# A change to a kernel

A Trainium2 kernel in raw Bass. Each change is traced through the code before it is run; then its result is given, and at the end why.

## The inputs

From the reference program:

~~~python
kernel_name = 'mk_decoder_postln_d2_seqx_r8_7eb2ee'
~~~

The reference program's inputs, by name, type and shape:

~~~text
x: float32 [8, 128, 256]
ctx_2048: float32 [8, 128, 256]
mask_Bx1xSxS_fk0: float32 [8, 1, 128, 128]
L0_attn_w_qkv: float32 [3072, 256]
L0_attn_w_out: float32 [256, 2048]
L0_attn_q_norm_w: float32 [64]
L0_attn_k_norm_w: float32 [64]
L0_xattn_Wq: float32 [256, 256]
L0_xattn_Wk: float32 [256, 256]
L0_xattn_Wv: float32 [256, 256]
L0_xattn_Wo: float32 [256, 256]
L0_xattn_gate: float32 [1, 32, 1, 1]
L0_ffn_gate_w: float32 [16, 256]
L0_ffn_w_gate: float32 [16, 176, 256]
L0_ffn_w_up: float32 [16, 176, 256]
L0_ffn_w_down: float32 [16, 256, 176]
L1_attn_W_qkv: float32 [768, 256]
L1_attn_b_qkv: float32 [768]
L1_attn_W_out: float32 [256, 256]
L1_attn_b_out: float32 [256]
L1_xattn_Wq: float32 [256, 256]
L1_xattn_bq: float32 [256]
L1_xattn_Wkv: float32 [256, 512]
L1_xattn_bkv: float32 [512]
L1_xattn_Wp: float32 [256, 256]
L1_xattn_bp: float32 [256]
L1_ffn_gate_w: float32 [256, 768]
L1_ffn_up_w: float32 [256, 768]
L1_ffn_down_w: float32 [768, 256]
L1_ffn_gate_scale: float32 [768]
L1_ffn_up_scale: float32 [768]
L1_ffn_down_scale: float32 [256]
~~~

## The kernel

This version passes the check below. Parts that the changes do not touch are left out, as marked.

~~~python
from contextlib import ExitStack
import numpy as np
import concourse.bass as bass
from concourse import mybir
F32 = mybir.dt.float32
BF16 = mybir.dt.bfloat16
FP8 = mybir.dt.float8e4
U32 = mybir.dt.uint32
I16 = mybir.dt.int16
FP16 = mybir.dt.float16
ALU = mybir.AluOpType
ACT = mybir.ActivationFunctionType
X = mybir.AxisListType.X
REDUCE_ABSMAX = bass.bass_isa.ReduceOp.absmax
P = 128
TILES = 8
D = 256
KD = D // P
# ... lines 19 to 27 left out
STK = 64
# ... lines 29 to 34 left out
HB0 = [sum(HB[:j]) for j in range(len(HB))]
RING = 16 * P
XB = 3
# ... lines 38 to 44 stand in the diff
    def __init__(self, keys):
        self.at = {key: n for n, key in enumerate(keys)}
        self.count = len(keys)
        assert len(self.at) == self.count
    def done(self, tile, key):
        return self.at[key] + 1
MIXED = [("x", 0), ("a", 0), ("x", 1), ("a", 1), ("x", 2), ("a", 2), ("x", 3), ("a", 3), ("x", 4), ("x", 5), ("x", 6),
         ("x", 7)]
LAST = TILES - 1
# ... lines 54 to 61 left out
AFTER = {0: [("x1",)], 1: [("qkx",)], 2: [("vx",)], 3: [("k",), ("qk",)],
         4: [("h", 0)], 5: [("q0",), ("d", 0)], 6: [("q1",), ("h", 1)], 7: [("kT",), ("d", 1)],
         8: [("q2",), ("h", 2), ("qT", 0)], 9: [("d", 2)], 10: [("q3",), ("h", 3), ("qT", 1)], 11: [("d", 3)],
# ... lines 65 to 69 left out
PROJ = ["k", "q0", "q1", "q2", "q3", "v"]
OWN, NEXT_BUT_ONE = ("h", "d"), ("k", "q0", "q1", "q2", "q3", "v", "kT", "qT", "r", "s")
def mixed(b):
    return b < LAST
def beside_expert(b, e, table):
    return [(what, *j) for what, *j in table.get(e, [])
# ... lines 76 to 81 left out
OPENING_PROJECTIONS = [("k", 0), ("q0", 0), ("v", 0), ("q1", 0), ("ck", 0), ("cv", 0), ("q2", 0), ("q3", 0), ("k", 1),
                       ("q0", 1), ("q1", 1), ("k2", 0), ("v2", 0), ("q2", 1), ("qkx", 0), ("q3", 1), ("vx", 0),
# ... lines 84 to 136 left out
GROUPS0 = [group for b in range(-1, TILES) for group in phase(b)]
G0 = Order(GROUPS0)
LANES, XINS = 2, 3
# ... lines 140 to 146 stand in the diff
X5_TURN, X5_FIRST, X5_REST, X5_SECOND, X5_LAST = 0, 1, 3, 4, 6
SCALE2, BIAS5 = 8, 2
HT = TILES // 2
# ... lines 150 to 156 stand in the diff
        keys += [("p", None if s is None else G1 * s + g) for g in (2, 3)] + [("qk1", p)]
# ... lines 158 to 164 stand in the diff
    keys += [("down", t) for t in range(HT)]
    return [(key, n) for key, n in keys if n is not None]
# ... lines 167 to 174 stand in the diff
    return 4 * (4 * (g // 4) + i) + g % 4
def head1(g, i):
    return 4 * i + g
# ... lines 178 to 180 left out
    at, end = e * F, (e + 1) * F
    edges = [at] + [n for n in range(RING, EF, RING) if at < n < end] + [end]
    return list(zip(edges[:-1], edges[1:]))
class Layer:
    def __init__(self, sem, name, transposes, projections):
        self.t, self.p = transposes, projections
        self.proj = sem(f"proj{name}")
# ... lines 188 to 193 left out
        self.shifted = sem(f"shifted{name}")
# ... lines 195 to 197 left out
class Norms:
    def __init__(self, sem, name, res, stats, mean_var, rstd):
# ... lines 200 to 202 left out
        self.x_ready = sem(f"x_ready{name}")
class Lane:
    def __init__(self, sem, i, xinT, qk_pad, qkT, v_wide, att, attT, x4T, q2, stack, max2, x6):
# ... lines 206 to 208 left out
        self.att, self.attT, self.x4T, self.q2, self.stack, self.max2 = att, attT, x4T, q2, stack, max2
        self.x6 = x6
        self.stored = sem(f"stored_lane{i}")
def decoder(nc, a, mid, keys_dram, values_dram, out, debug=6):
    ctx = ExitStack()
    with ctx:
# ... lines 215 to 232 left out
            def take(self, *dims, dt=F32):
                n = int(np.prod(dims)) // (1 if dt is F32 else 2)
                v = self.ap[:, self.at:self.at + n]
                self.at += n
                if dt is not F32:
                    v = v.bitcast(dt)
                if len(dims) == 1:
                    return v
                names = "abc"[:len(dims)]
                return v.rearrange(f"p ({' '.join(names)}) -> p {' '.join(names)}",
                                   **{c: d for c, d in zip(names[:-1], dims)})
        over = Region(w_qkv0[:].rearrange("p a b -> p (a b)"))
        w_qkv1 = over.take(KD, 3 * D)
        w_out1 = over.take(KD, D)
        w_q2 = over.take(KD, D)
        w_p2 = over.take(KD, D)
        b_qkv1 = over.take(3 * D)
        b_out1, b_q2, b_p2, s_down1 = (over.take(D) for _ in range(4))
# ... lines 251 to 267 left out
        x4s = over.take(TILES, D)
        stackTs = over.take(TILES, 8 * P, dt=BF16)
        q2ss = over.take(TILES, 4, H1)
        rest = over
        ident = sb("ident", [P, P])
        ident_b = sb("ident_b", [P, P], BF16)
# ... lines 274 to 287 left out
        kf, kq, r1, r2 = (over.take(D) for _ in range(4))
# ... lines 289 to 333 left out
        att = sb("att", [P, D])
        attT = sb("attT", [P, KD, P])
# ... lines 336 to 343 left out
        stack = big[:, 1536:1536 + H1 * STK // 2].bitcast(BF16).rearrange("p (h d) -> p h d", h=H1)
        ps_s = ps("ps_s", [P, 2, 512])
        ps_o = ps("ps_o", [P, 2, 512])
        ps_t = ps("ps_t", [P, 2, 512])
        ps_p = ps("ps_p", [P, 2, 512])
        def score_bank(at):
            if at < KV0:
                return ps_s[:, at % 2, :]
            return (ps_p if at // 2 % 2 else ps_s)[:, at % 2, :]
        ps_e = [ps_s[:, 0, :], ps_s[:, 1, :], ps_o[:, 1, :]]
        ps_d = ps_o[:, 0, :]
        def sliding_bank(t, g):
            return ps_o[:, 1 if t else g % 2, :]
        def out0_bank(t):
            return ps_o[:, 1, 0:D] if t else ps_s[:, 0, 0:D]
        def q_place(t, j):
            return (second_q if t == 1 else big)[:, 512 * j:512 * (j + 1)]
# ... lines 361 to 369 stand in the diff
            return hT[:, k % 6, :] if k < HB0[6] else probsT[:, 0, (k - HB0[6]) * P:(k - HB0[6] + 1) * P]
        def hT_batch(j):
            k = HB0[j] % 6
# ... lines 373 to 414 left out
        L0, L1 = Layer(sem, "0", T0, P0), Layer(sem, "1", T1, P1)
        N0 = Norms(sem, "0", res, stats, mean_var, rstd)
        taken1 = sem("taken1")
        q2_ready = sem("q2_ready")
# ... lines 419 to 421 left out
        exp2 = sem("exp2")
# ... lines 423 to 454 left out
        lanes = [
            Lane(sem, 0, xinT=xinT[:], qk_pad=pads(big[:, 0:2 * H1 * PAD]), qkT=bigT[:, 0:8, :],
                 v_wide=rest.take(nv1), att=att[:], attT=attT[:], x4T=xaT[:], q2=rest.take(D), stack=stack,
                 max2=rest.take(2, H1), x6=xc[:]),
            Lane(sem, 1, xinT=outs.take(KD, P), qk_pad=pads(v_all[:, 0:2 * H1 * PAD]),
                 qkT=bigT[:, 8:16, :], v_wide=rest.take(nv1), att=dups.take(D), attT=dups.take(KD, P),
                 x4T=outs.take(KD, P), q2=rest.take(D), stack=stack_of(keys.take(H1 * STK // 2)),
# ... lines 462 to 470 left out
        swapped += [free.take(8 * P, dt=BF16) for _ in range(5, TILES)]
        tts, gs = squares, probs[:, 0:2, :]
        N4, N5, N6 = (Norms(sem, f"_{n}", *zip(*((r, rest.take(6), rest.take(2), rest.take(1)) for r in pair)))
                      for n, pair in ((4, (res[:], dups.take(D))), (5, (xa[:], dups.take(D))),
                                      (6, (free.take(D), free.take(D)))))
        assert nv1 >= (H1 - 1) * (HD1 + 1) + WIDE
        for used in (rest, freed, outs, keys, dups, free, *homes):
            assert used.at <= used.ap.shape[-1]
        xins = [xin[:], flat(ctxT[:]), xin2]
        ld_mid = [sem(f"ld_mid{i}") for i in range(XINS)]
        def lane_of(t):
            return lanes[t % LANES]
# ... lines 483 to 500 left out
        def _(sp):
# ... lines 502 to 515 left out
            sp.wait_ge(L0.proj, P0.done(0, ("q3", 0)))
# ... lines 517 to 534 left out
            for b in range(-1, TILES):
# ... lines 536 to 542 left out
                if m < TILES:
                    sp.wait_ge(N0.x_ready, NORMS0.done(0, ("x1", n)))
                    sp.dma_start(xin[:], a["x"][m]).then_inc(ld_xin, 16)
                if n == LAST:
# ... lines 547 to 549 left out
                    for t, src in ((w_qkv1, two("wT_qkv1")), (b_qkv1, row("L1_attn_b_qkv", 3 * D)),
                                   (w_out1, two("wT_out1")), (w_q2, two("L1_xattn_Wq")), (w_p2, two("L1_xattn_Wp")),
                                   (b_out1, row("L1_attn_b_out", D)), (b_q2, row("L1_xattn_bq", D)),
# ... lines 553 to 565 left out
                if m + 1 < TILES:
                    sp.wait_ge(L0.proj, P0.done(0, ("v", m)))
# ... lines 568 to 575 left out
                if 0 <= b < LAST:
                    sp.wait_ge(N0.x_ready, NORMS0.done(0, ("x3", b)))
                    sp.dma_start(mid[b], xc[:]).then_inc(mid_stored, 16)
            def load_mid(t):
                sp.dma_start(xins[t % XINS], mid[t]).then_inc(ld_mid[t % XINS], 16)
# ... lines 581 to 586 left out
            sp.wait_ge(N0.x_ready, TILES * 3)
# ... lines 588 to 599 left out
            for t in range(XINS, TILES):
                sp.wait_ge(N4.x_ready, t - XINS + 1)
                load_mid(t)
            def swap_halves(t):
                sp.wait_ge(L1.trans_taken, L1.t.done(0, ("qs", t)))
                sp.dma_start(swapped[t][STK:P], stackTs[0:STK, t]).then_inc(ld_swapped[t], 16)
                sp.dma_start(swapped[t][0:STK], stackTs[STK:P, t]).then_inc(ld_swapped[t], 16)
            sp.wait_ge(L1.proj, L1.p.done(0, ("v1", LAST)))
            for t in range(3):
# ... lines 609 to 619 stand in the diff
                        sp.wait_ge(out2, t * (H1 - 1) + h + 1)
                    else:
                        sp.wait_ge(L1.proj, L1.p.done(0, ("av", t)))
                sp.dma_start(n2T[:, u % TURNS].rearrange("p (a b) -> p a b", a=TILES), n2[:, u % TURNS].bitcast(BF16),
                             transpose=True).then_inc(turned2[u % TURNS], 16)
            for lane in lanes:
                sp.sem_inc(lane.stored, 16)
            for t in range(TILES):
                sp.wait_ge(N6.x_ready, t + 1)
                sp.dma_start(out[t], lane_of(t).x6).then_inc(lane_of(t).stored, 16)
            for lane in lanes:
                sp.wait_ge(lane.stored, 16 * TILES // LANES + 16)
        @block.gpsimd
        def _(pool):
# ... lines 634 to 660 left out
                    nc.gpsimd.partition_all_reduce(v_recip, v_scale[:], P, REDUCE_ABSMAX).then_inc(c_amax, 1)
                power(("x3", b))
            def power1(N, t):
# ... lines 664 to 670 stand in the diff
                nc.gpsimd.tensor_tensor(att2(n), att2(n), v_scale[:], ALU.mult).then_inc(heads_2, 1)
            def bias5(n):
                pool.wait_ge(N4.x_ready, n + 1)
                pool.wait_ge(L1.trans_taken, L1.t.done(0, ("x4", n)))
                nc.gpsimd.tensor_tensor(x4s[:, n], x4s[:, n], b_p2, ALU.add).then_inc(biased5, 1)
            for u in range(TILES * H1):
                t, h = u // H1, u % H1
                q2s, max2 = q2ss[:, t], lane_of(t).max2
# ... lines 679 to 684 stand in the diff
                    scale2(t - 1)
                if 1 <= t <= LAST and h == AGGR5:
                    power1(N5, t - 1)
            scale2(LAST)
            power1(N5, LAST)
            for t in range(TILES):
                power1(N6, t)
        @block.scalar
        def _(act):
# ... lines 694 to 701 left out
            def evac(L, key, dst, n=512):
                act.wait_ge(L.trans, L.t.done(0, key))
                src = ps_t[:, L.t.at[key] % 2, 0:n]
                nc.scalar.activation(dst, src.bitcast(BF16) if dst.dtype == BF16 else src, ACT.Copy)\
                    .then_inc(L.trans_taken, 1)
            def sums_evac(b, n):
# ... lines 708 to 710 left out
                nc.scalar.activation(oT[:, n % 2, :], ps_o[:, 0, :], ACT.Copy).then_inc(oT_ready, 1)
# ... lines 712 to 719 left out
            def heads_phase(b):
                groups, sets = phase(b), set_steps(b)
                for s in range(len(groups) + 2):
# ... lines 723 to 734 left out
                    if s < len(groups):
                        at = G0.at[groups[s]]
                        act.wait_ge(L0.shifted, at + 1)
# ... lines 738 to 741 left out
            def square(t, c):
                key = (PROJ[c], t)
                act.wait_ge(L0.proj, P0.done(0, key))
                if t or c >= 2:
                    act.wait_ge(msq, t * 5 + c - 1)
                nc.scalar.activation(squares[:, (t * 5 + c) % 2, :], ps_p[:, P0.at[key] % 2, :], ACT.Square)\
# ... lines 748 to 763 left out
            def exp_pair(pair):
                for g in (2 * pair, 2 * pair + 1):
                    act.wait_ge(L0.shifted, g + 1)
# ... lines 767 to 774 left out
            def beside_experts(b):
# ... lines 776 to 779 left out
                evac(L0, ("ox", b), flat(attT[:]), D)
# ... lines 781 to 784 left out
                nc.scalar.activation(router[:, 1, 0:E], ps_p[:, P0.at["logits", b] % 2, 0:E], ACT.Exp,
# ... lines 786 to 853 left out
            def turned(key, n, dst, w=512):
                evac(L1, (key, n), dst if len(dst.shape) == 2 else flat(dst), w)
            def exps(s, pair):
                for G in (G1 * s + 2 * pair, G1 * s + 2 * pair + 1):
                    act.wait_ge(L1.shifted, G + 1)
                    nc.scalar.activation(probs[:, G % 4, :], probs[:, G % 4, :], ACT.Exp, scale=HD1 ** -0.5)\
                        .then_inc(L1.exped, 1)
            def probs_turned(s, pair):
                for G in (G1 * s + 2 * pair, G1 * s + 2 * pair + 1):
                    if G >= 2:
                        act.wait_ge(L1.summed, G - 1)
                    turned("p", G, probsT[:, G % 2, :])
            for i in range(STEPS_A):
                p, s, q, r = at_a(i)
                if p is not None:
                    turned("x3", p, lane_of(p).xinT, D)
                if q is not None:
                    turned("o1", q, lane_of(q).attT, D)
                if r is not None:
                    turned("qs", r, stackTs[:, r])
# ... lines 874 to 876 left out
                if q is not None:
                    turned("x4", q, lane_of(q).x4T, D)
                if s is not None:
                    exps(s, 1)
                if p is not None:
                    turned("qk0", p, lane_of(p).qkT[:, 0:4, :])
                if s is not None:
                    probs_turned(s, 1)
                if p is not None:
                    turned("qk1", p, lane_of(p).qkT[:, 4:8, :])
            def oq_take(n):
                act.wait_ge(oq_turned, n + 1)
                nc.scalar.activation(flat(lane_of(n).attT), tile_bank(n), ACT.Copy).then_inc(oq_taken, 1)
            def x5_first(n):
                act.wait_ge(x5_turned, n + 1)
                nc.scalar.activation(x5p[:, 0, :, n * P:(n + 1) * P], turned_tile(n), ACT.Copy).then_inc(first5, 1)
# ... lines 893 to 900 stand in the diff
                q2s = q2ss[:, t]
                nc.scalar.activation(n2[:, u % TURNS], flat(shared_scores(u)[:]),
                                     ACT.Exp, scale=q2s[:, 0, h:h + 1], bias=lane_of(t).max2[:, 1, h:h + 1],
                                     accum_out=q2s[:, 3, h:h + 1]).then_inc(exp2, 1)
# ... lines 905 to 930 left out
        def _(dve):
# ... lines 932 to 939 left out
            step(nc.vector.tensor_copy(ident_b[:], ident[:]))
# ... lines 941 to 957 left out
            def bank(L, key, w=512):
                return ps_p[:, L.p.at[key] % 2, 0:w]
            def norm_start(key, src, psum=None):
# ... lines 961 to 964 left out
                else:
                    ready, taken, at = L0.proj, L0.proj_taken, P0.done(0, key)
                dve.wait_ge(ready, at)
                nc.vector.tensor_tensor(res, bank(L0, key, D) if psum is None else psum, src[:], ALU.add)\
# ... lines 969 to 975 left out
            def norm_end(norm, dst):
                dve.wait_ge(N0.rstd_ready, NORMS0.done(0, norm))
                nc.vector.tensor_scalar(dst[:], N0.res[:], N0.mean_var[:, 0:1], N0.rstd[:], ALU.subtract, ALU.mult)\
                    .then_inc(N0.x_ready, 1)
# ... lines 980 to 986 left out
            def group_step(groups, s):
# ... lines 988 to 990 left out
                if now:
# ... lines 992 to 994 left out
                    if is_masked(now):
                        if at >= 4:
                            dve.wait_ge(L0.trans, T0.done(0, ("p", *GROUPS0[at - 4])))
                        nc.vector.tensor_tensor(p, scores_of(at), mask_in[:].unsqueeze(1).broadcast_to([P, GH, P]),
                                                ALU.add).then_inc(L0.masked, 1)
                if ahead:
# ... lines 1001 to 1005 left out
                    nc.vector.tensor_tensor(q, q if is_masked(ahead) else scores_of(last),
                                            row_max[:, last % 4, :].unsqueeze(2).broadcast_to([P, GH, P]),
                                            ALU.subtract).then_inc(L0.shifted, 1)
# ... lines 1009 to 1054 left out
            def take(key, dst, n):
                dve.wait_ge(L0.proj, P0.done(0, key))
                nc.vector.tensor_copy(dst, heads(bank(L0, key, n * dst.shape[-1]), n)).then_inc(L0.proj_taken, 1)
# ... lines 1058 to 1093 left out
            def rotate_x(n):
                hh = HDX // 2
                dve.wait_ge(L0.proj, P0.done(0, ("qkx", n)))
                if not n:
                    dve.wait_ge(normed, 5 + 4)
                src = bank(L0, ("qkx", n)).rearrange("p (s h d) -> p s h d", s=2, h=HX)
                t1 = ropes[:, 0, :].rearrange("p (s h d) -> p s h d", s=2, h=HX)
                t2 = ropes[:, 1, :].rearrange("p (s h d) -> p s h d", s=2, h=HX)
                for s in range(2):
                    nc.vector.tensor_tensor(t1[:, s], src[:, s], rope_x[:, 0, s, :].unsqueeze(1)
                                            .broadcast_to([P, HX, HDX]), ALU.mult)
                    nc.vector.tensor_tensor(t2[:, s, :, 0:hh], src[:, s, :, hh:HDX], rope_x[:, 1, s, 0:hh].unsqueeze(1)
                                            .broadcast_to([P, HX, hh]), ALU.mult)
                    ins = nc.vector.tensor_tensor(t2[:, s, :, hh:HDX], src[:, s, :, 0:hh], rope_x[:, 1, s, hh:HDX]
                                                  .unsqueeze(1).broadcast_to([P, HX, hh]), ALU.mult)
# ... lines 1109 to 1112 left out
            def context_bias(n, what):
                dve.wait_ge(ld_kv2, 16 * 2)
                if what == "kf":
                    dve.wait_ge(L0.proj, P0.done(0, ("k2", n)))
                    nc.vector.tensor_tensor(kf, bank(L0, ("k2", n), D), b_kv2[:, 0:D], ALU.add)\
                        .then_inc(L0.proj_taken, 1)
                else:
                    dve.wait_ge(L0.proj, P0.done(0, ("v2", n)))
                    dve.wait_ge(values_stored, n * 16 + 16)
                    nc.vector.tensor_tensor(value_tile, bank(L0, ("v2", n), D), b_kv2[:, D:2 * D], ALU.add)\
                        .then_inc(L0.proj_taken, 1)
            def route(b):
                dve.wait_ge(L0.proj, P0.done(0, ("logits", b)))
                lg = bank(L0, ("logits", b), E)
# ... lines 1127 to 1140 left out
            def per_head(i):
                return key_scale[:, i, :].unsqueeze(2).broadcast_to([P, H1, HD1])
# ... lines 1143 to 1171 left out
            def round_fp8(name, j):
                src, dst = {"gate": (ffn_gate, w_gate1), "up": (ffn_up, w_up1), "down": (ffn_down, w_down1)}[name]
                src = src[:, j * PIECE:(j + 1) * PIECE]
                dst = flat(dst)[:, j * PIECE:(j + 1) * PIECE]
                f8a, f8b = round_low.bitcast(FP8)[:, 0:PIECE], round_high.bitcast(FP8)[:, 0:PIECE]
                if j == 0:
                    dve.wait_ge(ld_w["down1" if name == "down" else "ffn"], 16 if name == "down" else 16 * 2)
                step(nc.vector.tensor_scalar(f8a, src, FP8_MAX, -FP8_MAX, ALU.min, ALU.max, saturate=False))
                step(nc.vector.tensor_scalar(f8b, src, 0.5, None, ALU.mult, saturate=False))
                step(nc.vector.tensor_scalar(round_sel.bitcast(U32), src.bitcast(U32), 1, 31,
                                             ALU.logical_shift_left, ALU.logical_shift_right))
                step(nc.vector.tensor_copy(dst, f8a))
                step(nc.vector.tensor_scalar(round_two, f8b, 2.0, None, ALU.mult))
                step(nc.vector.copy_predicated(dst, round_sel.bitcast(U32), round_two))
            def beside_experts(b):
                n, m = b + 1, b + 2
# ... lines 1188 to 1193 stand in the diff
                    take(("cv", n), avx[:, :, 0:HDX], HX)
                sums_taken(b, 3)
                dve.wait_ge(o_read, b * 4 + 4)
                nc.vector.tensor_tensor(att[:], att[:], res[:], ALU.add).then_inc(heads_x, 1)
# ... lines 1198 to 1208 left out
                for e in range(E):
# ... lines 1210 to 1233 left out
                    if b == LAST and e == E - 4:
                        for lane in lanes:
                            step(nc.vector.memset(lane.stack, 0.0))
# ... lines 1237 to 1245 left out
            def pair_shifted(pair):
# ... lines 1247 to 1250 left out
                for g in (2 * pair, 2 * pair + 1):
# ... lines 1252 to 1254 left out
                    nc.vector.tensor_tensor(heads(probs[:, g % 4, :], GH), heads(score_bank(g), GH),
                                            row_max[:, g % 4, :].unsqueeze(2).broadcast_to([P, GH, P]),
                                            ALU.subtract).then_inc(L0.shifted, 1)
# ... lines 1258 to 1322 left out
            def norm_in(N, t, key, add, scale=None, more=None):
                res, stats, mean_var = (x[t % LANES] for x in (N.res, N.stats, N.mean_var))
                op = ALU.add if scale is None else ALU.mult
                if t >= LANES:
                    dve.wait_ge(N.x_ready, t - LANES + 1)
                if key == "down" and t >= HT:
                    dve.wait_ge(last_down, t - HT + 1)
                    link1(nc.vector.tensor_tensor(res, last_sums(t), scale, op))
                else:
                    dve.wait_ge(L1.proj, L1.p.done(0, (key, t)))
                    nc.vector.tensor_tensor(res, bank(L1, (key, t), D), add if scale is None else scale, op)\
                        .then_inc(L1.proj_taken, 1)
                    dve.wait_ge(L1.proj_taken, L1.p.done(0, (key, t)))
                link1(nc.vector.tensor_tensor(res, res, add if more is None else more, ALU.add))
                link1(nc.vector.bn_stats(stats, res))
                carry_wait()
                link1(nc.vector.bn_aggr(mean_var, stats))
                nc.vector.tensor_scalar(mean_var[:, 1:2], mean_var[:, 1:2], LN_EPS, None, ALU.add)\
                    .then_inc(N.varied, 1)
            def norm_out(N, t, dst):
                dve.wait_ge(N.rstd_ready, t + 1)
                nc.vector.tensor_scalar(dst, N.res[t % LANES], N.mean_var[t % LANES][:, 0:1], N.rstd[t % LANES],
                                        ALU.subtract, ALU.mult).then_inc(N.x_ready, 1)
            def shift_pair(s, pair):
                for G in (G1 * s + 2 * pair, G1 * s + 2 * pair + 1):
                    psum, m = heads(ps_s[:, G % 2, :], GH), row_max[:, G % 4, :]
# ... lines 1349 to 1353 left out
                    nc.vector.tensor_tensor(heads(probs[:, G % 4, :], GH), psum,
                                            m.unsqueeze(2).broadcast_to([P, GH, P]), ALU.subtract)\
                        .then_inc(L1.shifted, 1)
            def take(q):
                lane = lane_of(q)
                o1 = ps_o[:, q % 2, 0:H1 * (HD1 + 1)].rearrange("p (a m d) -> p m a d", a=4, d=HD1 + 1)
                r1x = recips[:, q % 2, 0:H1].rearrange("p (m a) -> p m a", a=4)
                dve.wait_ge(L1.summed, G1 * q + G1)
                link1(nc.vector.reciprocal(r1x, o1[:, :, :, HD1]))
                nc.vector.tensor_tensor(lane.att.rearrange("p (m a d) -> p m a d", a=4, d=HD1), o1[:, :, :, 0:HD1],
                                        r1x.unsqueeze(3).broadcast_to([P, H1 // 4, 4, HD1]), ALU.mult)\
                    .then_inc(taken1, 1)
            def add_bias(p, i):
                lane, name = lane_of(p), ("q1", "k1", "v1")[i]
                dst = lane.v[:, :, 0:HD1] if i == 2 else lane.qk_pad[:, H1 * i:H1 * (i + 1), 0:HD1]
# ... lines 1369 to 1375 stand in the diff
                nc.vector.tensor_tensor(q2, bank(L1, ("q2", q), D), b_q2, ALU.add).then_inc(L1.proj_taken, 1)
# ... lines 1377 to 1392 stand in the diff
                    take(q)
                if s is not None:
                    shift_pair(s, 0)
                if p is not None:
                    add_bias(p, 0)
                if q is not None:
                    norm_in(N4, q, "out1", xins[q % XINS], more=b_out1)
                if p is not None:
                    add_bias(p, 1)
                if q is not None:
                    norm_out(N4, q, x4s[:, q])
                if s is not None:
                    shift_pair(s, 1)
                if p is not None:
                    if p < LANES:
                        link1(nc.vector.memset(lane_of(p).v_wide, 1.0))
                    add_bias(p, 2)
                if i == 1:
                    dve.wait_ge(ld_values, 16)
                    nc.vector.tensor_tensor(values, values, v_recip.unsqueeze(1).broadcast_to([P, TILES, D]), ALU.mult)\
                        .then_inc(v_quantised, 1)
                    dve.wait_ge(v_quantised, 1)
# ... lines 1415 to 1422 stand in the diff
                key, r = ("av", t), recips[:, t % 2, 0:H1]
                dve.wait_ge(L1.proj, L1.p.done(0, key))
                link1(nc.vector.reciprocal(r, q2ss[:, t, 3, :]))
                nc.vector.scalar_tensor_tensor(heads(att2(t), H1), heads(bank(L1, key, D), H1), float(1 << 24),
                                               r.unsqueeze(2).broadcast_to([P, H1, HD1]), ALU.mult, ALU.mult)\
# ... lines 1428 to 1437 left out
            def add5(n):
                if n >= LANES:
                    dve.wait_ge(N5.x_ready, n - LANES + 1)
                dve.wait_ge(biased5, n + 1)
                dve.wait_ge(out2_done, n + 1)
                return nc.vector.tensor_tensor(N5.res[n % LANES], tile_bank(n), x4s[:, n], ALU.add)
# ... lines 1444 to 1455 left out
            def out5(n):
                norm_out(N5, n, x4s[:, n])
            dve.wait_ge(ld_w["scales1"], 16)
            link1(nc.vector.tensor_scalar(scales1[:, 2, :], scales1[:, 0, :], 0.5, None, ALU.mult))
# ... lines 1460 to 1470 stand in the diff
                    step5 = mark(add5(t - 1))
                if 1 <= t <= LAST and h == STATS5:
# ... lines 1473 to 1491 left out
            def in6(d):
                norm_in(N6, d, "down", None, scale=s_down1, more=x4s[:, d])
            def out6(d):
                dve.wait_ge(lane_of(d).stored, 16 * (d // LANES) + 16)
                norm_out(N6, d, lane_of(d).x6)
# ... lines 1497 to 1521 left out
        def _(pe):
            pe.wait_ge(ld_ident, 16)
            def project(L, key, xTi, w, col, width, kk=None):
                n, last = L.p.at[key], w.shape[1]
                kk = range(last) if kk is None else kk
                if n >= 2 and kk[0] == 0:
                    pe.wait_ge(L.proj_taken, L.p.done(0, key) - 2)
                for k in kk:
                    ins = nc.tensor.matmul(ps_p[:, n % 2, 0:width], xTi[:, k, :], w[:, k, col:col + width],
                                           start=(k == 0), stop=(k == last - 1))
                if kk[-1] == last - 1:
                    ins.then_inc(L.proj, 1)
            def transpose(L, key, src, nblocks, bf=False, fill=0, ready=None):
# ... lines 1535 to 1537 left out
                dense(ps_t[:, t % 2, :], fill)
                if ready:
                    pe.wait_ge(*ready)
                dst = ps_t[:, t % 2, :].bitcast(BF16) if bf else ps_t[:, t % 2, :]
                for i in range(nblocks):
                    ins = nc.tensor.transpose(dst[:, i * P:(i + 1) * P], src(i), ident_b[:] if bf else ident[:])
# ... lines 1544 to 1546 left out
            def dense(bank, count):
                for _ in range(count):
                    nc.tensor.matmul(bank.rearrange("p (a b) -> p a b", a=4), ident_b[:],
                                     ident_b[:].unsqueeze(1).broadcast_to([P, 4, P]), start=True, stop=True)
            def pair_scores(first):
                kind, t, g = first
                at = G0.at[first]
                if at < KV0:
                    if at:
                        pe.wait_ge(L0.shifted, at)
                else:
# ... lines 1558 to 1560 left out
                    else:
                        pe.wait_ge(L0.shifted, at - 2)
                if kind == "a":
                    for j in range(2):
                        nc.tensor.matmul(heads(score_bank(at + j), GH), ident_b[:],
                                         mask_window[:].unsqueeze(1).broadcast_to([P, GH, P]), start=True, stop=False)
# ... lines 1567 to 1644 left out
            def out0(n, blocks):
                if blocks[0] == 0:
                    if n:
                        pe.wait_ge(out0_ready, n * KV0 + KV0)
                    else:
                        pe.wait_ge(L0.shifted, KV0)
# ... lines 1651 to 1658 left out
            def down_batch(b, j):
# ... lines 1660 to 1665 left out
                ins.then_inc(downed if k < FB - 1 else L0.proj, 1)
# ... lines 1667 to 1708 left out
            def beside_experts(b):
                n, m = b + 1, b + 2
                following = n < TILES
                pe.wait_ge(L0.shifted, G0.done(0, phase(b)[-1]))
# ... lines 1713 to 1776 left out
            def opening():
# ... lines 1778 to 1821 left out
                project(L0, ("k2", 0), ctxT, w_kv2, 0, D)
# ... lines 1823 to 1828 left out
                project(L0, ("v2", 0), ctxT, w_kv2, D, D)
                out0(0, range(12, 16))
                k0_transposes(1)
                project_in(1, "q2")
# ... lines 1833 to 1838 left out
                project(L0, ("vx", 0), xT[1], w_x, 2 * D, D)
# ... lines 1840 to 1850 left out
            def turn(key, n, src, nblocks, bf=False):
                transpose(L1, (key, n), src, nblocks, bf=bf)
            def turned(key, n):
                pe.wait_ge(L1.trans_taken, L1.t.done(0, (key, n)))
            def causal_scores(s, pair):
                lane, G = lane_of(s), G1 * s + 2 * pair
                if G:
                    pe.wait_ge(L1.shifted, G)
                for j in range(2):
                    nc.tensor.matmul(heads(ps_s[:, j, :], GH), ident_b[:],
                                     mask_causal[:].unsqueeze(1).broadcast_to([P, GH, P]), start=True, stop=False)
                for n in range(GH):
                    for j in range(2):
                        g = 2 * pair + j
                        rows, at = slice(PAD * g, PAD * g + HD1), head1(g, n) // 4
                        ins = nc.tensor.matmul(ps_s[:, j, n * P:(n + 1) * P], lane.qkT[rows, at, :],
                                               lane.qkT[rows, 4 + at, :], start=False, stop=n == GH - 1)
                        if n == GH - 1:
                            ins.then_inc(L1.scores, 1)
            def causal_turns(s, pair):
                for G in (G1 * s + 2 * pair, G1 * s + 2 * pair + 1):
                    pe.wait_ge(L1.exped, G + 1)
                    turn("p", G, lambda n: probs[:, G % 4, n * P:(n + 1) * P], GH)
            def causal_sums(s, pair):
                w = HD1 + 1
                for G in (G1 * s + 2 * pair, G1 * s + 2 * pair + 1):
                    group_sum(L1, 0, G, lambda n: wide(ps_o[:, s % 2, :], GH * (G % G1) + n, w),
                              lambda n: wide(lane_of(s).v_wide, head1(G % G1, n), w))
            for i in range(STEPS_A):
                p, s, q, r = at_a(i)
                if s is not None:
                    turned("qk1", s)
                    causal_scores(s, 0)
                if p is not None:
                    pe.wait_ge(ld_mid[p % XINS], 16 * (p // XINS) + 16)
                    turn("x3", p, lambda k: xins[p % XINS][:, k * P:(k + 1) * P], KD)
                if q is not None:
                    pe.wait_ge(taken1, q + 1)
                    turn("o1", q, lambda k: lane_of(q).att[:, k * P:(k + 1) * P], KD)
                if r is not None:
                    pe.wait_ge(q2_ready, r + 1)
                    turn("qs", r, lambda n: lane_of(r).stack[:, 2 * n:2 * n + 2, :].rearrange("p a b -> p (a b)"), 8,
                         bf=True)
                if p is not None:
                    turned("x3", p)
                    project(L1, ("q1", p), lane_of(p).xinT, w_qkv1, 0, D)
                if q is not None:
                    turned("o1", q)
                    project(L1, ("out1", q), lane_of(q).attT, w_out1, 0, D)
                if s is not None:
                    causal_turns(s, 0)
                if p is not None:
                    project(L1, ("k1", p), lane_of(p).xinT, w_qkv1, D, D)
                if s is not None:
# ... lines 1905 to 1907 left out
                    if s >= 2:
                        pe.wait_ge(taken1, s - 1)
                    pe.wait_ge(L1.proj_taken, L1.p.done(0, ("v1", s)))
# ... lines 1911 to 1918 stand in the diff
                if p is not None:
                    pe.wait_ge(L1.proj_taken, L1.p.done(0, ("q1", p)))
                    turn("qk0", p, lambda n: padded(lane_of(p).qk_pad, 4 * n), 4)
                if s is not None:
                    causal_turns(s, 1)
                if q is not None:
                    turned("x4", q)
                    project(L1, ("q2", q), lane_of(q).x4T, w_q2, 0, D)
                if p is not None:
                    pe.wait_ge(L1.proj_taken, L1.p.done(0, ("k1", p)))
# ... lines 1929 to 1945 stand in the diff
                    ins = nc.tensor.transpose(tile_bank(n)[:, k * P:(k + 1) * P], att2(n)[:, k * P:(k + 1) * P], ident[:])
                ins.then_inc(oq_turned, 1)
            def out_project(n):
                pe.wait_ge(oq_taken, n + 1)
                for k in range(KD):
                    ins = nc.tensor.matmul(tile_bank(n), lane_of(n).attT[:, k, :], w_p2[:, k, :], start=(k == 0),
                                           stop=(k == KD - 1))
                ins.then_inc(out2_done, 1)
            def x5_turn(n):
                pe.wait_ge(N5.x_ready, n + 1)
                for k in range(KD):
                    ins = nc.tensor.transpose(tile_bank(n)[:, k * P:(k + 1) * P], x4s[:, n, k * P:(k + 1) * P], ident[:])
                ins.then_inc(x5_turned, 1)
            def gate_and_up(b):
                half, j = b // IB, b % IB
                if j == 0:
                    pe.wait_ge(parts5, HT * (half + 1))
# ... lines 1963 to 1969 stand in the diff
                            ins = nc.tensor.matmul(block_banks(b)[:, i, :], w[:, k, j * P:(j + 1) * P],
                                                   x5p[:, part, k, half * HALF:(half + 1) * HALF],
                                                   start=(k + part == 0), stop=(k == KD - 1 and part == 2))
                ins.then_inc(gate_up1, 1)
            for u in range(HEADS + SUM_LAG):
                if u < HEADS:
                    t, h = u // H1, u % H1
                    if h == 0:
                        turned("qs", t)
# ... lines 1979 to 1993 stand in the diff
                    v = u - SUM_LAG
                    t, h = v // H1, v % H1
                    av = L1.p.at["av", t]
                    if h == 0:
                        pe.wait_ge(L1.proj_taken, av - 1)
                        if t >= 2:
                            pe.wait_ge(rest5, t - 1)
                    keep_busy(av % 2)
                    pe.wait_ge(turned2[v % TURNS], 16 * (v // TURNS) + 16)
                    for n in range(TILES):
                        ins = nc.tensor.matmul(ps_p[:, av % 2, h * HD1:(h + 1) * HD1],
                                               n2T[:, v % TURNS, n * P:(n + 1) * P].bitcast(FP16),
                                               vals2[:, n, h * HD1:(h + 1) * HD1].bitcast(FP16), start=(n == 0),
                                               stop=(n == TILES - 1))
                    ins.then_inc(out2 if h < H1 - 1 else L1.proj, 1)
# ... lines 2009 to 2015 left out
                if u == HEADS:
# ... lines 2017 to 2024 left out
            def down(d):
                at = L1.p.at["down", d]
                pe.wait_ge(L1.proj_taken, at - 1)
                down_blocks(d, ps_p[:, at % 2, 0:D], range(IB)).then_inc(L1.proj, 1)
# ... lines 2029 to 2049 left out
def constants():
    pos = np.arange(P, dtype=np.float32)
    def tables(d):
# ... lines 2053 to 2056 left out
        return np.stack([np.cos(ang), np.sin(ang) * sign], 1).astype(np.float32)
# ... lines 2058 to 2064 left out
    c["rope_x"] = np.stack([x * np.float32(HDX ** -0.5), x], 2).astype(np.float32)
    return c
def lay_out(inputs):
# ... lines 2068 to 2081 left out
    both = np.concatenate([g["L0_ffn_w_gate"], g["L0_ffn_w_up"]], axis=1)
# ... lines 2083 to 2086 left out
    arrays["ffn_scales"] = np.ascontiguousarray(np.stack([g["L1_ffn_gate_scale"], g["L1_ffn_up_scale"]])
# ... lines 2088 to 2090 left out
def build(nc, arrays, debug=6):
# ... lines 2092 to 2095 left out
    keys = nc.dram_tensor("keys", (TILES, P, H1 // 2, P), BF16, kind="Internal").ap()
# ... lines 2097 to 2106 left out
~~~

## The check

Each version is built for the chip and then run in the instruction-level simulator with its race detector on. The run must end, and the outputs must be finite and agree with the reference within bounds. A version can fail by a data race, a semaphore race, a deadlock, NaN or inf, wrong values, a read of memory that it has not written, or a refusal by the build. The simulator fills memory that was never written with NaN and refuses most reads of bytes that still belong to an earlier tile.

## Change 1, to the kernel above

~~~diff
--- before.py
+++ after.py
@@ -38,7 +38,6 @@
 FBS = [2, 2, 1, 1]
 FB0 = [sum(FBS[:j]) for j in range(len(FBS))]
 WIDE = 128
-IDLE_FILL = 11
 GX = HX // GH
 G1 = H1 // GH
 class Order:
@@ -140,7 +139,8 @@
 TURNS = 6
 SUM_LAG = 5
 TURN_LAG = 7
-STEPS_A = TILES + 3
+STEPS_A = TILES + 1
+HEAD_START = 10
 def at_a(i):
     return [n if 0 <= n < TILES else None for n in (i, i - 1, i - 2, i - 3)]
 OQ_TURN, OQ_TAKE, OUT2, ADD5, STATS5, AGGR5, OUT5 = 10, 10, 11, 12, 13, 14, 15
@@ -150,7 +150,7 @@
 HALF = HT * P
 def transposes1():
     keys = []
-    for i in range(STEPS_A):
+    for i in range(STEPS_A + 2):
         p, s, q, r = at_a(i)
         keys += [("x3", p), ("o1", q), ("qs", r)]
         keys += [("p", None if s is None else G1 * s + g) for g in (0, 1)] + [("x4", q), ("qk0", p)]
@@ -158,7 +158,7 @@
     return [(key, n) for key, n in keys if n is not None]
 def projections1():
     keys = []
-    for i in range(STEPS_A):
+    for i in range(STEPS_A + 2):
         p, s, q, r = at_a(i)
         keys += [("q1", p), ("out1", q), ("k1", p), ("v1", p), ("q2", q)]
     keys += [("av", t) for t in range(TILES)]
@@ -167,8 +167,7 @@
 T1, P1 = Order(transposes1()), Order(projections1())
 PIECE = 512
 PIECES = [(name, j) for name in ("gate", "up", "down") for j in range(KD * I1 // PIECE)]
-ROUND_FROM = 2
-assert ROUND_FROM + len(PIECES) <= STEPS_A
+ROUND_AT = {i: PIECES[i:i + 1] for i in range(1, len(PIECES))}
 def head0(g, i):
     return 8 * (g // 2) + g % 2 + 2 * i
 def headx(g, i):
@@ -361,9 +360,9 @@
         def turned_heads(t):
             return (q0T, k0T) if t else (first_q0T, first_k0T)
         def shared_scores(u):
-            return (ps_s, ps_o, ps_t)[u % 3]
+            return (ps_s, ps_o)[u % 2] if u < HEAD_START else (ps_t, ps_s, ps_o)[(u - HEAD_START) % 3]
         def block_banks(b):
-            return ps_s if b % 2 == 0 else ps_o
+            return (ps_s, ps_o)[b % 2]
         def last_sums(d):
             return (ps_t if d < HT + 2 else block_banks(2 * IB - 2))[:, d % 2, 0:D]
         def hT_block(k):
@@ -609,11 +608,12 @@
                 swap_halves(t)
             sp.wait_ge(L1.scores, TILES * G1)
             swap_halves(5)
-            sp.wait_ge(L1.proj, L1.p.done(0, ("q2", LAST)))
-            for t in (3, 4, 6, 7):
-                swap_halves(t)
             for u in range(TILES * H1):
                 sp.wait_ge(exp2, u + 1)
+                if u == HEAD_START:
+                    sp.wait_ge(L1.proj, L1.p.done(0, ("q2", LAST)))
+                    for n in (3, 4, 6, 7):
+                        swap_halves(n)
                 if u >= TURNS:
                     t, h = (u - TURNS) // H1, (u - TURNS) % H1
                     if h < H1 - 1:
@@ -664,7 +664,7 @@
                 pool.wait_ge(N.varied, t + 1)
                 nc.gpsimd.tensor_tensor(N.rstd[t % LANES], N.mean_var[t % LANES][:, 1:2], neg_half[:, 0:1], ALU.pow)\
                     .then_inc(N.rstd_ready, 1)
-            for t in range(TILES):
+            for t in range(LAST):
                 power1(N4, t)
             def scale2(n):
                 pool.wait_ge(L1.proj_taken, L1.p.done(0, ("av", n)))
@@ -679,6 +679,8 @@
                 pool.wait_ge(maxed2, u + 1)
                 nc.gpsimd.tensor_scalar(max2[:, 1, h:h + 1], max2[:, 0, h:h + 1], q2s[:, 2, h:h + 1], LN255, ALU.mult,
                                         ALU.add).then_inc(max2_ready, 1)
+                if u == 1:
+                    power1(N4, LAST)
                 if h == BIAS5:
                     bias5(t)
                 if t >= 1 and h == SCALE2:
@@ -893,8 +895,14 @@
             def x5_second(n):
                 act.wait_ge(rest5, n + 1)
                 nc.scalar.activation(x5p[:, 1, :, n * P:(n + 1) * P], tmp_tile(n), ACT.Copy).then_inc(second5, 1)
+            turned("o1", LAST, lane_of(LAST).attT, D)
+            turned("qs", LAST - 1, stackTs[:, LAST - 1])
             for u in range(TILES * H1):
                 t, h = u // H1, u % H1
+                if u == 3:
+                    turned("x4", LAST, lane_of(LAST).x4T, D)
+                if u == 8:
+                    turned("qs", LAST, stackTs[:, LAST])
                 act.wait_ge(max2_ready, u + 1)
                 if u >= TURNS:
                     act.wait_ge(turned2[u % TURNS], 16 * (u // TURNS))
@@ -1188,6 +1196,8 @@
                 following = n < TILES
                 if not b:
                     dve.wait_ge(act_prep, 1)
+                if b == LAST:
+                    round_fp8(*PIECES[0])
                 sums_taken(b, 2)
                 if following:
                     take(("ck", n), heads(ak_flat, HX), HX)
@@ -1369,7 +1379,7 @@
                 dve.wait_ge(L1.proj, L1.p.done(0, (name, p)))
                 nc.vector.tensor_tensor(dst, heads(bank(L1, (name, p), D), H1),
                                         heads(b_qkv1[:, D * i:D * (i + 1)], H1), ALU.add).then_inc(L1.proj_taken, 1)
-            def queries(q):
+            def queries_scaled(q):
                 lane, q2s = lane_of(q), q2ss[:, q]
                 q2 = lane.q2
                 dve.wait_ge(L1.proj, L1.p.done(0, ("q2", q)))
@@ -1377,16 +1387,25 @@
                 dve.wait_ge(L1.proj_taken, L1.p.done(0, ("q2", q)))
                 link1(nc.vector.tensor_scalar(q2, q2, HD1 ** -0.5, None, ALU.mult))
                 link1(nc.vector.tensor_reduce(q2s[:, 0, :], heads(q2, H1), X, ALU.max, apply_absolute_value=True))
+            def queries_rounded(q):
+                q2s, q2 = q2ss[:, q], lane_of(q).q2
                 link1(nc.vector.tensor_scalar(q2s[:, 0, :], q2s[:, 0, :], 1.0 / 127.0, 1e-8, ALU.mult, ALU.max))
                 link1(nc.vector.reciprocal(q2s[:, 1, :], q2s[:, 0, :]))
                 link1(nc.vector.tensor_tensor(heads(q2, H1), heads(q2, H1), q2s[:, 1, :].unsqueeze(2)
                                               .broadcast_to([P, H1, HD1]), ALU.mult))
                 link1(nc.vector.tensor_scalar(q2, q2, ROUND, ROUND, ALU.add, ALU.subtract))
+            def queries_stacked(q):
+                lane, q2s = lane_of(q), q2ss[:, q]
+                q2 = lane.q2
                 link1(nc.vector.tensor_scalar(q2, q2, 127.0, -127.0, ALU.min, ALU.max))
                 nc.vector.tensor_scalar(q2s[:, 2, :], q2s[:, 0, :], -1.0, None, ALU.mult)
                 for part in range(3):
                     ins = nc.vector.tensor_copy(lane.stack[:, :, 16 * part:16 * part + 16], heads(q2, H1))
                 ins.then_inc(q2_ready, 1)
+            def queries(q):
+                queries_scaled(q)
+                queries_rounded(q)
+                queries_stacked(q)
             for i in range(STEPS_A):
                 p, s, q, r = at_a(i)
                 if q is not None:
@@ -1415,8 +1434,8 @@
                     nc.vector.tensor_scalar(values, values, ROUND, ROUND, ALU.add, ALU.subtract).then_inc(v_quantised, 1)
                     dve.wait_ge(v_quantised, 2)
                     nc.vector.tensor_scalar(vals2[:].bitcast(FP16), values, 127.0, -127.0, ALU.min, ALU.max).then_inc(v_quantised, 1)
-                if ROUND_FROM <= i < ROUND_FROM + len(PIECES):
-                    round_fp8(*PIECES[i - ROUND_FROM])
+                for piece in ROUND_AT.get(i, ()):
+                    round_fp8(*piece)
                 if q is not None:
                     queries(q)
             def take_shared(t):
@@ -1460,11 +1479,22 @@
             nc.vector.tensor_tensor(scales1[:, 3, :], scales1[:, 2, :], scales1[:, 1, :], ALU.mult)\
                 .then_inc(scaled_scales, 1)
             dve.wait_ge(scaled_scales, 1)
+            take(LAST)
             for u in range(TILES * H1):
                 t, h = u // H1, u % H1
                 max2 = lane_of(t).max2
                 dve.wait_ge(s2, u + 1)
                 nc.vector.tensor_reduce(max2[:, 0, h:h + 1], flat(shared_scores(u)[:]), X, ALU.max).then_inc(maxed2, 1)
+                if u == 1:
+                    norm_in(N4, LAST, "out1", xins[LAST % XINS], more=b_out1)
+                if u == 2:
+                    norm_out(N4, LAST, x4s[:, LAST])
+                if u == 4:
+                    queries_scaled(LAST)
+                if u == 5:
+                    queries_rounded(LAST)
+                if u == 6:
+                    queries_stacked(LAST)
                 if t >= 1 and h == TURN_LAG:
                     take_shared(t - 1)
                 if 1 <= t <= LAST and h == ADD5:
@@ -1911,8 +1941,6 @@
                     causal_sums(s, 0)
                 if p is not None:
                     project(L1, ("v1", p), lane_of(p).xinT, w_qkv1, 2 * D, D)
-                if q == LAST:
-                    dense(ps_s[:, 1, :], IDLE_FILL)
                 if q is not None:
                     pe.wait_ge(N4.x_ready, q + 1)
                     turn("x4", q, lambda k: x4s[:, q, k * P:(k + 1) * P], KD)
@@ -1929,17 +1957,16 @@
                     turn("qk1", p, lambda n: padded(lane_of(p).qk_pad, 16 + 4 * n), 4)
                 if s is not None:
                     causal_sums(s, 1)
-                if LAST in (s, q):
-                    dense(ps_s[:, 1, :], IDLE_FILL if s == LAST else 18)
             pe.wait_ge(ld_keys, 16 * 4)
             pe.wait_ge(v_quantised, 3)
-            pe.wait_ge(L1.shifted, TILES * G1)
-            pe.wait_ge(taken1, TILES)
             HEADS = TILES * H1
             def keep_busy(bank):
                 for _ in range(4):
                     nc.tensor.matmul(ps_p[:, bank, D:2 * D].rearrange("p (a b) -> p a b", a=2), ident_b[:],
                                      ident_b[:].unsqueeze(1).broadcast_to([P, 2, P]), start=True, stop=True)
+            def queries_turned(n):
+                pe.wait_ge(q2_ready, n + 1)
+                turn("qs", n, lambda j: lane_of(n).stack[:, 2 * j:2 * j + 2, :].rearrange("p a b -> p (a b)"), 8, bf=True)
             def out_turn(n):
                 pe.wait_ge(heads_2, n + 1)
                 for k in range(KD):
@@ -1963,7 +1990,7 @@
                 if b >= 2:
                     pe.wait_ge(fused, b - 1)
                 else:
-                    pe.wait_ge(exp2, HEADS - 1 + b)
+                    pe.wait_ge(exp2, HEADS - 2 + b)
                 for i, w in ((0, w_gate1), (1, w_up1)):
                     for k in range(KD):
                         for part in range(3):
@@ -1979,15 +2006,36 @@
                         pe.wait_ge(ld_swapped[t], 16 * 2)
                     psum = shared_scores(u)
                     own, other = (w.rearrange("p (a b) -> p a b", a=8) for w in (stackTs[:, t], swapped[t]))
-                    if u == 2:
+                    if u == 0:
+                        pe.wait_ge(L1.shifted, TILES * G1)
+                    if u == 1:
+                        pe.wait_ge(taken1, TILES)
+                    if u == HEAD_START:
                         turned("qs", LAST)
-                    if u >= 3:
+                    if 2 <= u < HEAD_START:
+                        pe.wait_ge(exp2, u - 1)
+                    if u > HEAD_START:
                         pe.wait_ge(exp2, u - 2)
                     for n in range(2):
                         r = slice(STK * n, STK * n + STK)
                         ins = nc.tensor.matmul(psum[:, n, :], (own if h % 2 == n else other)[r, h // 2, :],
                                                keys2T[r, h % 2, :, h // 2, :], start=True, stop=True)
                     ins.then_inc(s2, 1)
+                    if u == 0:
+                        pe.wait_ge(taken1, TILES)
+                        turn("o1", LAST, lambda k: lane_of(LAST).att[:, k * P:(k + 1) * P], KD)
+                        queries_turned(LAST - 1)
+                    if u == 1:
+                        turned("o1", LAST)
+                        project(L1, ("out1", LAST), lane_of(LAST).attT, w_out1, 0, D)
+                    if u == 3:
+                        pe.wait_ge(N4.x_ready, TILES)
+                        turn("x4", LAST, lambda k: x4s[:, LAST, k * P:(k + 1) * P], KD)
+                    if u == 4:
+                        turned("x4", LAST)
+                        project(L1, ("q2", LAST), lane_of(LAST).x4T, w_q2, 0, D)
+                    if u == 8:
+                        queries_turned(LAST)
                 if u < SUM_LAG:
                     keep_busy(L1.p.at["av", 0] % 2)
                 else:
~~~

### Trace

1. The hunks, in order.
- `IDLE_FILL` goes. `STEPS_A` becomes 9 and `HEAD_START = 10` is new.
- `transposes1` and `projections1` still run 11 steps.
- `ROUND_AT` replaces `ROUND_FROM`: piece 0 moves to `beside_experts(LAST)`, the others to steps 1 onward.
- `shared_scores` uses `ps_s`/`ps_o` for u < 10, then `ps_t, ps_s, ps_o`. `block_banks` is only rewritten.
- SP moves swaps 3, 4, 6, 7 into u == 10.
- Pool moves `power1(N4, LAST)` to u == 1.
- ACT moves tile 7's evacuations and `qs` 6 to before the loop, u == 3 and u == 8.
- DVE splits `queries`. It does `take(LAST)` before the loop and the rest of tile 7 at u = 1, 2, 4, 5, 6.
- PE drops the `dense` fills and does tile 7's `o1`, `out1`, `x4`, `q2`, `qs` inside the head loop. The waits on `L1.shifted`, `taken1` and `exp2` move.

2. Order tables. Phase A now ends at i = 8 with s=7, q=6, r=5. The table steps i = 9 and 10 add transposes `o1` 7, `qs` 6, `x4` 7, `qs` 7, and projections `out1` 7, `q2` 7. PE issues `o1` 7 and `qs` 6 at u=0, `x4` 7 at u=3, `qs` 7 at u=8, with `out1` at u=1 and `q2` at u=4. ACT evacuates in the same order. The indices agree with the counts.

3. Score banks, first trips. At u=0, `ps_s` follows the wait `L1.shifted >= TILES * G1`. At u=1, `ps_o` follows `taken1 >= 8`, given by `take(LAST)` before DVE's loop. At u=2, `ps_s` needs exp 0, and the wait is `exp2 >= 1`. At u=9, `ps_o` needs exp 7, and the wait is 8. These hold.

4. Changeover. u=10 takes `ps_t` after `turned("qs", LAST)`, which covers every earlier evacuation. u=11 takes `ps_s`, last used at u=8, and waits `exp2 >= 9`. u=12 takes `ps_o`, last used at u=9, and waits 10. u=13 returns to `ps_t` with 11. All are enough.

5. Tail. HEADS is 128. u=125 is `ps_s`, 126 is `ps_o`, 127 is `ps_t`. Block 0 waits `exp2 >= 126`, which is exp 125 done; block 1 waits 127, which is exp 126 done. `ps_t` is later used by `last_sums`. The sum v=127 waits for `turned2`, whose DMA SP issues after `exp2 >= 128`, and the second half's parts need that sum. The callers of the last sums are left out.

6. Can the new chain deadlock? PE u=0 needs `q2_ready >= 7` from `queries(6)` at DVE step 8, whose `q2` 6 projection is already issued. ACT evacuates `o1` 7 and `qs` 6 before exp 0. PE u=1 projects `out1` 7. DVE u=1 raises `maxed2` before waiting for it. Pool gives `max2_ready` 2 and then `rstd` for tile 7, so DVE u=2 reaches `norm_out`. PE u=3 issues scores 3 and then transposes `x4`, while ACT waits for that before exp 3. PE's scores 4 need only `exp2 >= 3`, which exists. There is no cycle.

7. The end of that chain: DVE u=6 raises `q2_ready` to 8. PE u=8 transposes and ACT evacuates before exp 8. PE u=9 needs `exp2 >= 8`, already reached with exp 7. SP at u=10 waits for `exp2` 11, `q2` 7 and `qs` 7, all earlier on PE. Sums at u=10 are v=5, needing only earlier DMAs. The chain completes.

8. Lane 1's buffers. `att` of tile 5 was read by `o1` 5 before `out1` 5, and DVE waited for that projection in `norm_in`, so `take(7)` is safe. `stack` of tile 5 was transposed at PE step 8, before scores 6, which DVE's u=6 wait covers. `res` is guarded by `N.x_ready >= 6`. Whether `n2`, `n2T` or the swap homes alias lane buffers stands in left-out lines.

9. Rounding. Where `round_low`, `round_high`, `w_gate1` and the raw weights live during the last expert phase is left out. `j == 0` still waits for its load. No verdict comes from here. The old assertion gives at most 9 pieces, so keys 1 to 8 fit in 9 steps.

10. `ps_p` is next. Let N be the index of `("av", 0)`. Then `q2` 7 is N-1, `out1` 7 is N-2, `q2` 6 is N-3 and `out1` 6 is N-4. So `out1` 7 stands in bank N % 2, columns 0:256. For `av` 0, PE waits `proj_taken >= N - 1`, exactly the completion of `out1` 7's read, so the sums themselves are safe.

11. Does anything else on PE touch bank N % 2 before that read ends? For u < `SUM_LAG` = 5 the loop runs `keep_busy(L1.p.at["av", 0] % 2)`. That is four matmuls into `ps_p[:, bank, D:2 * D]`, bank N % 2. In the earlier version all of `out1` 7 was over before the head loop: the `x4` transpose had waited for `N4.x_ready`. So was `q2` 7, in the other bank.

12. By hand, u=1: scores 1, then `turned("o1", LAST)`, then `project(L1, ("out1", LAST), ...)` filling bank N % 2 and raising `L1.proj`. Next on PE comes `keep_busy(N % 2)`, with no wait. DVE, after its reduction for u=1, runs `norm_in`, whose first operation reads `bank(L1, ("out1", 7), D)`, the same bank over all 128 partitions. It waits only on `L1.proj`.

13. Is the pair ordered from elsewhere? DVE's wait is met by the projection, which precedes the fills. PE's u=2 wait `exp2 >= 1` depends on exp 0 only, so u=2's fills are also free of the read. Only u=3's `N4.x_ready >= 8` orders later fills after it. Thus eight matmuls write the bank with nothing ordering them against DVE's read.

14. The columns are disjoint (0:256 against 256:512), so the bytes do not overlap. The Trainium skill's PSUM page says the hazard goes by bank and quadrant: a TensorE write against a VectorE read raises a collision even at disjoint columns, and the reader mostly gets wrong data. `start=True` clears only bits there, and `out1`'s group is finished, so no value is lost that way.

15. `q2` 7 at u=4 is in bank (N-1) % 2, and the fill of u=4 goes to the other one. Later `keep_busy(av % 2)` calls follow the `proj_taken` and `rest5` waits at h == 0. The conflict is confined to u=1 and u=2.

16. Ranking: the order tables, score banks, semaphore counts and engine chain close. The one uncovered pair is PE's `keep_busy` writes against DVE's read of `out1` 7 in the same `ps_p` bank. The forecast is a PSUM bank conflict between PE and DVE, reported as a data race. The remaining doubt is whether the detector counts disjoint columns of a bank.

Verdict before the run: it fails with a data race (chance of passing: 30 in 100).

### Result

The version failed with a data race.

~~~text
PsumBankConflict: PSUM bank conflict (core 0): DVE READ(ps_p) and the earlier PE WRITE(ps_p) both use PSUM bank 6, partitions 0-31, and nothing orders them: the earlier instruction is PE instruction #4729 and engine DVE is only synchronized with PE instructions through #4719.
Prior Instruction I-15897 :  PE Matmult out=[dt.float32@ps_p_set+256:[[1024, 128], [1, 256]]] in=[dt.bfloat16@ident_b_set:[[128, 128], [0, 2], [1, 128]], dt.bfloat16@ident_b_set:[[128, 128], [1, 128]]] start_tensor_calc=True stop_tensor_calc=True tile_size=(128, 128) tile_position=(0, 0) 
Current Instruction I-8577 : DVE TensorTensor wait:S[proj1]>=39 out=[dt.float32@kdup_set+512:[[1024, 128], [1, 256]]] in=[dt.float32@ps_p_set:[[1024, 128], [1, 256]], dt.float32@ctxT_set:[[256, 128], [1, 256]]] op=AluOpType.add  update:S[proj_taken1]++1
~~~

## Trying a fix

Steps 10 to 13 found it: `proj1` >= 39 marks `out1` 7 at index 38, bank 6 is `ps_p` bank 40 % 2, and +256 is column `D` of `keep_busy`. DVE is synchronized only through PE #4719, and fill #4729 lies beyond that.

~~~diff
--- before.py
+++ after.py
@@ -2038,5 +2038,5 @@
                         queries_turned(LAST)
                 if u < SUM_LAG:
-                    keep_busy(L1.p.at["av", 0] % 2)
+                    keep_busy((L1.p.at["av", 0] + (u in (1, 2))) % 2)
                 else:
                     v = u - SUM_LAG
~~~

At u = 1 and 2 the fills go to the other bank, whose last reader, `queries(6)`, ended before the `q2_ready` wait at u = 0. The `q2` 7 projection comes only at u = 4. From u = 3 the `N4.x_ready` wait orders the original bank. No count changes and no wait is added, so no new deadlock arises. The remaining risk is a second fault that this one hid, above all buffer aliases in left-out lines. Chance of passing: 76 in 100.

The patched version passed the check.

The pass confirms that the bank of the fills at u = 1 and 2 was the fault; the patched version was not run on a chip. The patch cures it: those eight matmuls now write the bank whose last reader, `queries(6)`, ended before the `q2_ready` wait at u = 0. It adds no wait and keeps every fill and all of the change. The pass also shows no alias fault in the simulator. The later `keep_busy(av % 2)` needs no mending.

## Why change 1 failed

The rule comes from the message and from the Trainium skill's PSUM page: two engines conflict by bank and quadrant, even at disjoint columns. Before the change, the `x4` transpose waited for `N4.x_ready` of tile 7 ahead of the head loop, so DVE's read was over before any `keep_busy` fill. On a chip an overlap raises PSUM_COLLISION and can corrupt DVE's read.

The trace in hindsight. The forecast before the first run was right and reached the real cause. Step 11 found the fills in bank N % 2, and steps 12 and 13 decided it. The result settles step 16's doubt: the checker does count disjoint columns of one bank. Steps 5, 8 and 9 left the last sums' callers, aliasing of lane buffers and rounding buffers to left-out lines. The patched version's pass shows no fault there in the simulator.

To carry over. When a projection and its read are moved into a loop that also issues filler matmuls, compute the bank of each and check that the filler uses a bank, or quadrants of it, with no pending access by another engine, or waits for that access to complete, or that the access itself waits for the filler or a later matmul to complete, even where the columns are disjoint.
